# A change to a kernel

A Trainium2 kernel in raw Bass. Each change is traced through the code before it is run; then its result is given, and at the end why.

## The inputs

From the reference program:

~~~python
kernel_name = 'mk_prb_d1_jaxref_r4_bb15a5'
~~~

The reference program's inputs, by name, type and shape:

~~~text
L0_attn_x: float32 [2, 2048, 256]
L0_attn_w_down_q: float32 [128, 256]
L0_attn_w_down_kv: float32 [128, 256]
L0_attn_w_up_q: float32 [1024, 128]
L0_attn_w_up_k: float32 [1024, 128]
L0_attn_w_up_v: float32 [1024, 128]
L0_attn_w_out: float32 [256, 1024]
L0_attn_ln_scale: float32 [256]
L0_attn_ln_bias: float32 [256]
L0_ffn_router_w: float32 [256, 16]
L0_ffn_w_gate_up: float32 [16, 256, 512]
L0_ffn_w_down: float32 [16, 256, 256]
~~~

## The kernel

This version passes the check below. Parts that the changes do not touch are left out, as marked.

~~~python
from contextlib import ExitStack
import concourse.bass as bass
import numpy as np
from concourse import mybir
ALU = mybir.AluOpType
ACT = mybir.ActivationFunctionType
AX = mybir.AxisListType
F32 = mybir.dt.float32
F32R = mybir.dt.float32r
U32 = mybir.dt.uint32
P = 128
B, S, D = 2, 2048, 256
H, DH = 16, 64
E, F = 16, 256
LATENT = 128
TOKENS = B * S
TILES = TOKENS // P
CH = 512
CT = CH // P
KD = D // P
KT = S // P
# ... lines 22 to 24 left out
PAIRS = B * H // 2
CHOICES = 2
HD = DH // 2
QUARTERS = [(slice(DH * u + HD * odd, DH * u + HD * (odd + 1)), slice(DH * odd + HD * u, DH * odd + HD * (u + 1)))
            for u in range(2) for odd in range(2)]
SLOT_TILES = 80
assert SLOT_TILES >= CHOICES * TOKENS // P + E - 1
def need(eng, semaphore, value):
    if isinstance(value, int) and value <= 0:
        return
    eng.wait_ge(semaphore, value)
def within(n, total):
    return not isinstance(n, int) or 0 <= n < total
class Memory:
    def __init__(self, nc, ctx, whole):
        self.nc, self.ctx, self.whole = nc, ctx, whole
    def sb(self, name, shape, dtype=F32):
# ... lines 42 to 47 stand in the diff
            return ctx.enter_context(nc.semaphore(name))
        self.ahead_in = sem("ahead_in")
        self.latent_out = sem("latent_out")
        self.kept_v = [sem(f"kept_v{u}") for u in range(2)]
        self.experts_named = sem("experts_named")
        self.weighed = sem("weighed")
        self.dn_in = sem("dn_in")
        self.lo_done = sem("lo_done")
        self.stored = [sem(f"stored{u}") for u in range(4)]
        self.xt_set = sem("xt_set")
        self.y_set = sem("y_set")
# ... lines 59 to 64 stand in the diff
               cos_t, sin_t, cos_sb, sin_sb, both, before, earlier_sb, all_ones, wdq_sb, wdkv_sb, done):
    CHUNKS = TOKENS // CH
    AHEAD_OF_ROUTE = 2
# ... lines 68 to 70 left out
    PICKS = 6
# ... lines 72 to 75 left out
    with ExitStack() as ctx:
# ... lines 77 to 118 left out
        consts_set = m.sem("consts_set1")
# ... lines 120 to 153 left out
        def _(sp):
            def load(n):
                sp.dma_start(xn_all[:, tiles(n), :], x_t[n]).then_inc(x_loaded[n], 16)
            def load_down(n):
                sp.wait_ge(scattered[n], 16 * CHOICES * TILES // QUARTER)
                sp.wait_ge(norm2, TILES // QUARTER * (n + 1))
                experts = slice(E // QUARTER * n, E // QUARTER * (n + 1))
                sp.dma_start(dn_sb[:, experts, :, :], w_dn[:, experts, :, :]).then_inc(done.dn_in, 16)
            load(0)
            sp.dma_start(ident[:, :], identity).then_inc(ident_in, 16)
# ... lines 164 to 178 left out
            sp.dma_start(qk_first[:, :, :], w_qk[0]).then_inc(ahead_in, 16)
            for n in range(CHUNKS):
                sp.wait_ge(norm1, CT * (n + 1))
                experts = slice(E // CHUNKS * n, E // CHUNKS * (n + 1))
                sp.dma_start(gu_sb[:, experts, :, :], w_gu[:, experts, :, :]).then_inc(ahead_in, 16)
# ... lines 184 to 199 left out
        def _(dve):
            PER = 2 * CT + 1
            def statistics(n, src, moments, var_eps, small):
# ... lines 203 to 208 left out
                nc.vector.tensor_scalar(var_eps[:, tiles(n)], moments[:, tiles(n), 1], EPS, None, ALU.add).then_inc(small, 1)
# ... lines 210 to 219 left out
            def normalise2(n):
# ... lines 221 to 225 left out
                for j in range(CT):
                    t = CT * n + j
                    nc.vector.tensor_scalar(xn2[n % 2][:, j, :], xn_all[:, t, :], moments2[:, t, 0:1], rstd2[:, t:t + 1],
                                            ALU.subtract, ALU.mult).then_inc(norm2, 1)
            def scale_and_shift(n):
                need(dve, latent, 2 * (n - 1))
                for k in range(KD):
                    dve.wait_ge(turned2, KD * n + k + 1)
                    nc.vector.tensor_scalar(hT_c[n % 2][:, k, :], t_bank[2 + k][:, :], scale_sb[:, k:k + 1],
                                            bias_sb[:, k:k + 1], ALU.mult, ALU.add).then_inc(evac_h, 1)
            def pick(n):
                at, base = tiles(n), PICKS * n
# ... lines 238 to 264 left out
            def give_slots():
                dve.wait_ge(counted, 2)
                count, place = t_bank[1][:, 0:E], t_bank[0][:, :].rearrange("p (t e) -> p t e", e=E)
                at, picked = upto
# ... lines 269 to 337 left out
        def _(act):
# ... lines 339 to 350 left out
            def latents(n, order):
                part = latent_parts()[order][0]
                act.wait_ge(latent, 2 * n + order + 1)
                nc.scalar.activation(cT[:, part, CH * n:CH * (n + 1)], c_bank[part][:, :], ACT.Copy).then_inc(latent_out, 1)
# ... lines 355 to 380 left out
        def _(pool):
            PER = 2 * CT + 1
            def power1(n):
                pool.wait_ge(small1, PER * (n + 1))
                nc.gpsimd.tensor_tensor(rstd1[:, tiles(n)], var_eps1[:, tiles(n)], minus_half[:, tiles(n)], ALU.pow).then_inc(rstd1_set, 1)
            def power2(low, high):
                at = slice(CT * low, CT * high)
                pool.wait_ge(small2, PER * high)
                nc.gpsimd.tensor_tensor(rstd2[:, at], var_eps2[:, at], minus_half[:, at], ALU.pow).then_inc(rstd2_set, 1)
            def sum_choices(n):
                pool.wait_ge(picked_set, PICKS * (n + 1))
                for t in range(CT * n, CT * (n + 1)):
                    pool.wait_ge(before_set, t + 1)
                    nc.gpsimd.tensor_tensor(before[:, t + 1, :], before[:, t, :], both[:, t, :], ALU.add).then_inc(before_set, 1)
            nc.gpsimd.memset(minus_half[:, :], -0.5).then_inc(consts_set, 1)
            nc.gpsimd.memset(zeros[:, :], 0.0).then_inc(zeros_set, 1)
            nc.gpsimd.memset(all_ones[:, :], 1.0).then_inc(consts_set, 1)
            nc.gpsimd.memset(before[:, 0, :], 0.0).then_inc(before_set, 1)
            pool.wait_ge(consts_set, 2)
# ... lines 400 to 416 left out
            for k in range(CHOICES * TILES):
# ... lines 418 to 420 left out
                nc.gpsimd.indirect_dma_start(slot_rows, bass.IndirectOffsetOnAxis(ap=slots[:, choice, t:t + 1], axis=0),
                                             xn_all[:, t, :], None).then_inc(scattered[t // (TILES // QUARTER)], 16)
        @block.tensor
        def _(pe):
            def turn(n, src, done, evac, banks, turned):
                pe.wait_ge(done, CT * (n + 1))
                for k in range(KD):
                    need(pe, evac, KD * (n - 1) + k + 1)
                    for j in range(CT):
                        mm = nc.tensor.transpose(banks[k][:, j * P:(j + 1) * P], src[:, j, k * P:(k + 1) * P], ident[:, :])
                    mm.then_inc(turned, 1)
# ... lines 432 to 438 left out
            def router_logits(n):
                pe.wait_ge(evac_x, KD * (n + 1))
                need(pe, routed_out, n)
                for j in range(CT):
                    for k in range(KD):
                        mm = nc.tensor.matmul(c_bank[0][:, j * E:(j + 1) * E], xnT_c[n % 2][:, k, j * P:(j + 1) * P],
                                              router_sb[:, k, :], start=(k == 0), stop=(k == KD - 1))
                mm.then_inc(routed, 1)
            def latents(n, order):
                part, w = latent_parts()[order]
                pe.wait_ge(evac_h, KD * (n + 1))
                need(pe, latent_out, 2 * (n - 1) + order + 1)
                for k in range(KD):
                    mm = nc.tensor.matmul(c_bank[part][:, :], w[:, k, :], hT_c[n % 2][:, k, :], start=(k == 0), stop=(k == KD - 1))
                mm.then_inc(latent, 1)
            def count_choices():
                pe.wait_ge(consts_set, 2)
# ... lines 456 to 458 left out
                pe.wait_ge(before_set, TILES + 1)
                nc.tensor.matmul(t_bank[1][:, 0:E], all_ones[:, :], before[:, TILES, :], start=True, stop=True).then_inc(counted, 1)
                nc.tensor.matmul(t_bank[0][:, :], all_ones[:, :], before[:, 0:TILES, :].rearrange(flat), start=False, stop=True
                                 ).then_inc(counted, 1)
            def values(n):
                pe.wait_ge(latent_out, 2 * n + 1)
                for half in range(2):
                    for j in range(CT):
                        need(pe, v_out, VN * n + CT * half + j - 1)
                        nc.tensor.matmul(v_bank[j % 2][:, :], cT[:, 1, CH * n + j * P:CH * n + (j + 1) * P],
                                         wuv_sb[:, half * CH:(half + 1) * CH], start=True, stop=True).then_inc(v_done, 1)
# ... lines 470 to 493 left out
            for n in range(2, CHUNKS):
                latents(n, 0)
                latents(n, 1)
                if n + 1 < CHUNKS:
# ... lines 498 to 510 stand in the diff
    BY_VECTOR = 4
    AHEAD = 4
    with ExitStack() as ctx:
        m = Memory(nc, ctx, whole)
        dn_sb = xn_all[:, :, :].rearrange("p (e k) d -> p e k d", k=F // P)
        turned = [m.sb(f"turned{u}", [P, CH]) for u in range(2)]
        by_sin = [m.sb(f"by_sin{u}", [P, CH]) for u in range(2)]
        qk_sb = [qk_first, m.sb("qk_second", [P, 2, P])]
        hi = [m.sb(f"hi{u}", [P, CH], F32R) for u in range(DEEP)]
        lo = [m.sb(f"lo{u}", [P, CH], F32R) for u in range(DEEP)]
        rowsT = [m.sb(f"rowsT{u}", [P, KD, P]) for u in range(2)]
        work = m.sb("work", [P, 8, F])
# ... lines 523 to 530 stand in the diff
        cos_done = m.sem("cos_done")
        sin_done = m.sem("sin_done")
        sin_first = m.sem("sin_first")
        rot_done = m.sem("rot_done")
        hi_done = m.sem("hi_done")
        lo_done = done.lo_done
        stored = done.stored
        rows_in = [m.sem(f"rows_in{u}") for u in range(AHEAD)]
        xt_done = m.sem("xt_done")
        xt_set = done.xt_set
# ... lines 541 to 543 left out
        gt_done = m.sem("gt_done")
        gt_set = m.sem("gt_set")
        y_done = m.sem("y_done")
        y_set = done.y_set
        y_kept = done.y_kept
# ... lines 549 to 561 stand in the diff
        def _(sp):
            def load_rows(f):
                need(sp, xt_done, f - AHEAD + 1)
                sp.dma_start(rows[f % AHEAD][:, :], slot_rows.rearrange("(t p) d -> t p d", p=P)[f]).then_inc(rows_in[f % AHEAD], 16)
            def step(s, f):
# ... lines 567 to 573 left out
                if f is not None and 0 < f <= SLOT_TILES - AHEAD:
                    load_rows(f + AHEAD - 1)
                if 0 <= s - 1 < STEPS:
                    pair, part, at = place(s - 1)
                    sp.wait_ge(hi_done, s)
# ... lines 579 to 584 stand in the diff
            sp.wait_ge(done.weighed, 1)
            each(step)
            for u in range(DEEP):
                sp.wait_ge(stored[u], 32 * (STEPS // DEEP))
            for u in range(2):
                sp.wait_ge(y_kept[u], 16 * (SLOT_TILES // 2))
        @block.tensor
        def _(pe):
            pe.wait_ge(done.ahead_in, 16 * (TOKENS // CH + 3))
            pe.wait_ge(done.latent_out, 2 * (TOKENS // CH))
            def step(s, f):
                if f == 1:
                    pe.wait_ge(done.experts_named, 1)
                if f is not None and 0 <= f - 1 < SLOT_TILES:
                    gu_expert = pe.value_load(tile_expert[0:1, f - 1:f], min_val=0, max_val=E - 1)
                if f is not None and 0 <= f - 3 < SLOT_TILES:
                    dn_expert = pe.value_load(tile_expert[0:1, f - 3:f - 2], min_val=0, max_val=E - 1)
                if s < STEPS:
                    pair, part, _ = place(s)
# ... lines 604 to 607 left out
                    nc.tensor.matmul(pr_bank[s % BANKS][:, :], qk_sb[pair % 2][:, part, :],
                                     cT[:, part, S * sequence + CH * (s % 4):S * sequence + CH * (s % 4 + 1)],
# ... lines 610 to 612 left out
                if f < SLOT_TILES:
                    pe.wait_ge(rows_in[f % AHEAD], 16 * (f // AHEAD + 1))
                    need(pe, xt_set, f)
                    for k in range(KD):
                        mm = nc.tensor.transpose(xt_bank[:, P * k:P * (k + 1)], rows[f % AHEAD][:, P * k:P * (k + 1)], ident[:, :])
                    mm.then_inc(xt_done, 1)
                if 0 <= f - 1 < SLOT_TILES:
                    pe.wait_ge(xt_set, f)
                    need(pe, gated_set, f - 2)
                    for k in range(KD):
                        mm = nc.tensor.matmul(gu_bank[(f - 1) % 2][:, :], rowsT[(f - 1) % 2][:, k, :],
                                              gu_sb[:, bass.ds(gu_expert, 1), k, :].rearrange("p e f -> p (e f)"),
                                              start=(k == 0), stop=(k == KD - 1))
                    mm.then_inc(g_done, 1)
                if 0 <= f - 2 < SLOT_TILES:
                    pe.wait_ge(gated_set, f - 1)
                    need(pe, gt_set, f - 2)
                    for k in range(F // P):
                        mm = nc.tensor.transpose(gt_bank[:, P * k:P * (k + 1)], gated[f % 2][:, P * k:P * (k + 1)], ident[:, :])
                    mm.then_inc(gt_done, 1)
                if 0 <= f - 3 < SLOT_TILES:
                    if f == 3:
                        pe.wait_ge(done.dn_in, 16 * QUARTER)
                    pe.wait_ge(gt_set, f - 2)
                    need(pe, y_set, f - 3)
                    for k in range(F // P):
                        mm = nc.tensor.matmul(y_bank[:, 0:D], gatedT[(f - 3) % 2][:, k, :],
# ... lines 640 to 645 stand in the diff
                eng.wait_ge(sin_done, count - BY_VECTOR)
            else:
                need(eng, sin_first, count)
        @block.scalar
        def _(act):
            def load_first(n):
                to, rows_of = QUARTERS[n // 2]
                if n % 2 == 0:
                    act.dma_start(q_first[to, :, :].bitcast(F32), qk_scratch[0][rows_of, 0:2, 0:CH]).then_inc(q_early, 16)
                else:
                    act.dma_start(k_first[to, :, :].bitcast(F32), qk_scratch[0][rows_of, 2:4, :]).then_inc(k_early, 16)
            def step(s, f):
# ... lines 658 to 662 left out
                if s < STEPS:
                    act.wait_ge(pr_done, s + 1)
                    sine_done(act, s - 1)
                    for half in range(2):
                        to, at = slice(P // 2 * half, P // 2 * (half + 1)), slice(P // 2 * (1 - half), P // 2 * (2 - half))
                        nc.scalar.activation(turned[s % 2][to, :], pr_bank[s % BANKS][at, :], ACT.Copy).then_inc(flip_done, 1)
                if 0 <= s - 1 < STEPS:
                    v = (s - 1) % DEEP
                    if s == 1:
                        for half in range(2):
                            act.wait_ge(done.kept_v[half], 16 * (TOKENS // CH))
# ... lines 674 to 676 left out
                    nc.scalar.activation(hi[v][:, :], pr_bank[(s - 1) % BANKS][:, :], ACT.Copy).then_inc(hi_done, 1)
                if f is None:
                    return
                if 0 <= f - 1 < SLOT_TILES:
                    act.wait_ge(g_done, f)
                    need(act, gated_set, f - 2)
                    nc.scalar.activation(silu[(f - 1) % 2][:, :], gu_bank[(f - 1) % 2][:, 0:F], ACT.Silu).then_inc(silu_done, 1)
                if 0 <= f - 2 < SLOT_TILES:
                    act.wait_ge(gt_done, f - 1)
                    need(act, y_done, f - 3)
                    nc.scalar.activation(gatedT[f % 2][:, :, :], gt_bank[:, 0:F].rearrange("p (k t) -> p k t", t=P), ACT.Copy).then_inc(gt_set, 1)
                if 0 <= f - 3 < SLOT_TILES:
                    act.wait_ge(y_done, f - 2)
                    need(act, y_kept[(f - 3) % 2], 16 * ((f - 3) // 2))
                    nc.scalar.activation(y[(f - 3) % 2][:, :], y_bank[:, 0:D], ACT.Copy).then_inc(y_set, 1)
            each(step)
        @block.vector
        def _(dve):
            def sine(s):
                need(dve, rot_done, s - 1)
                nc.vector.tensor_tensor(by_sin[s % 2][:, :], turned[s % 2][:, :], sin_sb[:, place(s)[2]], ALU.mult).then_inc(sin_first, 1)
            def step(s, f):
                if 0 <= s - 1 < STEPS:
                    sine_done(dve, s)
                    dve.wait_ge(cos_done, s)
                    bank = pr_bank[(s - 1) % BANKS]
                    nc.vector.tensor_tensor(bank[:, :], bank[:, :], by_sin[(s - 1) % 2][:, :], ALU.add).then_inc(rot_done, 1)
                if f is not None and f < SLOT_TILES:
                    dve.wait_ge(xt_done, f + 1)
                    need(dve, g_done, f - 1)
                    nc.vector.tensor_copy(rowsT[f % 2][:, :, :], xt_bank[:, 0:D].rearrange("p (k t) -> p k t", t=P)).then_inc(xt_set, 1)
                if s < STEPS:
                    dve.wait_ge(flip_done, 2 * (s + 1))
                    nc.vector.tensor_tensor(pr_bank[s % BANKS][:, :], pr_bank[s % BANKS][:, :], cos_sb[:, place(s)[2]], ALU.mult).then_inc(cos_done, 1)
                    if s == 0:
                        sine(s)
                if 0 <= s - 1 < STEPS:
# ... lines 714 to 718 left out
                    nc.vector.tensor_tensor(lo[v][:, :], pr_bank[(s - 1) % BANKS][:, :], hi[v][:, :], ALU.subtract).then_inc(lo_done, 1)
                if f is not None and 0 <= f - 1 < SLOT_TILES:
                    dve.wait_ge(silu_done, f)
# ... lines 722 to 727 stand in the diff
            for s in range(BY_VECTOR, STEPS):
# ... lines 729 to 736 stand in the diff
    PLAIN = KT - 3
    ADDS = PLAIN
    HALF = KT // 2
# ... lines 740 to 751 stand in the diff
        probs = m.sb("probs", [P, 2 * KT, CH])
        pair_sum = m.sb("pair_sum", [P, 2, CH])
        sums = [m.sb(f"sums{n}", [P, 2, CH]) for n in range(2)]
        half_sum = m.sb("half_sum", [P, 2, CH])
        o_raw = m.sb("o_raw", [P, CH])
# ... lines 757 to 780 stand in the diff
        pv_done = m.sem("pv_done")
        o_out = m.sem("o_out")
        pair_done = m.sem("pair_done")
# ... lines 784 to 788 left out
        rsum_set = m.sem("rsum_set")
        norm_done = m.sem("norm_done")
        op_done = m.sem("op_done")
# ... lines 792 to 798 stand in the diff
        passed3, passed4 = m.sem("passed3"), m.sem("passed4")
        mixed = m.sem("mixed")
        def experts_ended(eng):
            for stored in done.stored:
                eng.wait_ge(stored, 32 * (PAIRS * 8 // len(done.stored)))
            for kept in done.y_kept:
                eng.wait_ge(kept, 16 * (SLOT_TILES // 2))
# ... lines 806 to 822 left out
        def _(sp):
            def load_q(pair, n):
                at = slice(CH * n, CH * (n + 1))
                for to, rows in QUARTERS:
                    sp.dma_start(q_hl[n][to, :, :].bitcast(F32), qk_scratch[pair][rows, 0:2, at]).then_inc(q_in[n], 16)
            def load_k(pair, w):
                for to, rows in QUARTERS:
                    sp.dma_start(k_hl[w][to, :, :].bitcast(F32), qk_scratch[pair][rows, 2:4, :]).then_inc(k_in[w], 16)
            def load_v(pair, w):
                b, pair_of_b = pair // PAIRS_B, pair % PAIRS_B
                for c in range(QC):
                    sp.dma_start(v_sb[w][:, :, CT * c:CT * (c + 1), :].rearrange("p h j d -> p h (j d)"),
                                 v_scratch[QC * b + c][:, bass.ds(2 * pair_of_b, 2), :, :].rearrange("p h j d -> p h (j d)")
# ... lines 836 to 846 stand in the diff
            load_w(0, 0)
            sp.dma_start(acc[:, :, :], x.rearrange("(t p) d -> p t d", p=P)).then_inc(acc_in, 16)
            load_k(1, 1)
            load_v(1, 1)
            load_w(1, 1)
            def turn(i, last):
                for w in range(2):
                    if last and w == 1:
                        return
                    for n in range(QC):
                        sp.wait_ge(s_done, KT * (2 * QC * i + QC * w + n + 1))
                        sp.sem_inc(passed4, 1)
                        load_q(2 * i + w + 1, n)
                    if not last:
                        sp.wait_ge(pv_done, KT * (2 * QC * i + QC * w + QC))
                        sp.sem_inc(passed4, 1)
# ... lines 863 to 865 left out
                        sp.sem_inc(passed4, 1)
# ... lines 867 to 883 left out
        def _(pe):
            def maxima(i, c, s):
                i, c = after(i, c)
                w, slot = c // QC, c % QC
                q, keys = P * (s // 4), CH * (s % 4)
                if s == 0 and slot == 0:
                    pe.wait_ge(k_in[w], K_LOAD * (i + 1))
# ... lines 891 to 901 stand in the diff
                                          start=True, stop=True)
                mm.then_inc(a_done, 1)
            def scores(g, c, s):
                w, slot = c // QC, c % QC
                keys = slice(P * s, P * (s + 1))
# ... lines 907 to 911 left out
                for k_part, q_part in ((0, 0), (1, 0), (0, 1)):
                    for u in range(2):
                        head = slice(DH * u, DH * (u + 1))
# ... lines 915 to 918 left out
                for u in range(2):
                    head = slice(DH * u, DH * (u + 1))
                    mm = nc.tensor.matmul(own(c, s)[:, u, :], ones_row[head, :], row_max[head, :], start=False, stop=True)
                mm.then_inc(s_done, 1)
            def values(g, i, c, s):
                w = c // QC
                if s == 0:
                    pe.wait_ge(exp_done, KT * (g + 1) - 1)
                    if c % QC == 0:
                        pe.wait_ge(v_in[w], V_LOAD * (i + 1))
                if s == KT - 1:
                    pe.wait_ge(exp_done, KT * (g + 1))
                for u in range(2):
                    mm = nc.tensor.matmul(own(c, 0)[DH * u:DH * (u + 1), 0, :], v_sb[w][:, u, s, :],
                                          probs[:, 2 * s + u, :], start=(s == 0), stop=(s == KT - 1))
                mm.then_inc(pv_done, 1)
            def denominators(g, c):
# ... lines 936 to 940 left out
                for u in range(2):
                    mm = nc.tensor.matmul(own(c, 0)[DH * u:DH * (u + 1), 1, :], ones_sum[:, :], sums[(c - 1) % 2][:, u, :],
                                          start=True, stop=True)
                mm.then_inc(l_done, 1)
            def maxima_rows(g, c):
                if isinstance(g, int) and g == -1:
                    pe.wait_ge(done.y_set, SLOT_TILES)
                    pe.wait_ge(consts_in, 48)
                    pe.wait_ge(consts_set, 1)
                    pe.wait_ge(blank_set, 2)
                pe.wait_ge(negmax_set, g + 2)
                need(pe, rsum_set, 3 * g - 2)
                for u in range(2):
                    mm = nc.tensor.matmul(own(c, 0)[DH * u:DH * (u + 1), 1, 0:P], neg_max[:, u, :], ident[:, :], start=True, stop=True)
                mm.then_inc(row_done, 1)
            def output(g, i, c):
# ... lines 957 to 960 left out
                if ends:
                    pe.wait_ge(max_done, KT * GROUPS)
                    for u in range(22):
                        head = slice(DH * (u % 2), DH * (u % 2 + 1))
                        nc.tensor.matmul(a_bank[0][:, u % 2, :], q_hl[QC - 1][head, 0, 0:P], k_hl[1][head, 0, 0:CH], start=True, stop=True)
                pe.wait_ge(norm_done, g)
                for t in range(CT):
                    if ends and t == CT // 2:
                        mm.then_inc(op_half, 1)
                    for u in range(2):
                        q = P * t + DH * u
                        mm = nc.tensor.matmul(own(c, 1)[DH * u:DH * (u + 1), t // 2, D * (t % 2):D * (t % 2 + 1)],
                                              normed[:, q:q + DH], w_pair[w][:, :], start=True, stop=True)
# ... lines 974 to 984 stand in the diff
                        values(g, i, c, s)
                    if s == 1 and within(g - 1, GROUPS):
                        denominators(g, c)
                    if s == 5 and within(g + 1, GROUPS):
                        maxima_rows(g, c)
                    if s == 8 and within(g - 1, GROUPS):
# ... lines 991 to 993 left out
        def _(act):
            def group(g, i, c):
# ... lines 996 to 1000 left out
                for s in range(KT):
# ... lines 1002 to 1006 left out
                    act.wait_ge(s_done, KT * g + s + 1)
                    nc.scalar.activation(probs[:, 2 * s:2 * s + 2, :], own(c, s)[:, :, :], ACT.Exp, scale=SCALE
                                         ).then_inc(exp_done, 1)
                if isinstance(g, int) and g == 0:
                    act.wait_ge(acc_in, 16)
                    act.wait_ge(keep_set, 2)
                    for t in range(TILES):
                        nc.scalar.activation(acc[:, t, :], acc[:, t, :], ACT.Identity, bias=keep_shift[:, t:t + 1],
                                             scale=keep_scale[:, t:t + 1]).then_inc(acc_set, 1)
                act.wait_ge(pv_done, KT * (g + 1))
                need(act, norm_done, g)
                nc.scalar.activation(o_raw[:, :], own(c, 0)[:, 0, :], ACT.Copy).then_inc(o_out, 1)
# ... lines 1019 to 1031 stand in the diff
                                        ).then_inc(max_done, 1)
            def negate_maxima(g):
                dve.wait_ge(max_done, KT * (g + 2))
                need(dve, row_done, g + 1)
                nc.vector.tensor_reduce(neg_max[:, :, 0:CT], maxes[:, :, :, :], AX.X, ALU.max, negate=True
                                        ).then_inc(negmax_set, 1)
            def invert(g, c):
                dve.wait_ge(l_done, g)
# ... lines 1040 to 1045 left out
                if within(g, GROUPS):
                    dve.wait_ge(exp_done, KT * (g + 1))
                nc.vector.transpose(own(c, 1)[:, 0, :].rearrange("p (b j) -> p b j", j=32),
                                    l_inv[:, :].unsqueeze(2).broadcast_to([P, CH // 32, 32])).then_inc(rsum_set, 1)
            def normalise(g, c):
                dve.wait_ge(rsum_set, 3 * g)
                need(dve, op_done, g - 1)
                nc.vector.tensor_tensor(normed[:, :], own(c, 1)[:, 0, :], o_raw[:, :], ALU.mult).then_inc(norm_done, 1)
            def spread_rows(g, c):
                if isinstance(g, int) and g == -1:
                    dve.wait_ge(consts_in, 48)
# ... lines 1057 to 1061 left out
            def sum_last(g, n):
                if n == 0:
                    need(dve, add_done, ADDS * g)
                    dve.wait_ge(exp_done, KT * (g + 1))
# ... lines 1066 to 1069 left out
                nc.vector.tensor_tensor(pair_sum[:, :, :], first, second, ALU.add).then_inc(pair_done, 1)
            def sum_half(g, low, high):
                for s in range(low, high):
                    dve.wait_ge(exp_done, KT * g + s + 1)
                    need(dve, half_done, s - HALF - 1)
                    first = probs[:, 2 * HALF:2 * HALF + 2, :] if s == HALF + 1 else half_sum[:, :, :]
                    nc.vector.tensor_tensor(half_sum[:, :, :], first, probs[:, 2 * s:2 * s + 2, :], ALU.add).then_inc(half_done, 1)
            def add_output(g, i, c):
                i1, c1 = (i, c - 1) if c > 0 else (i - 1, PER - 1)
                tile = TILES // B * (i1 // (PAIRS_B // 2)) + CT * (c1 % QC)
                at = acc[:, bass.ds(tile, CT), :]
                if isinstance(g, int) and g == GROUPS:
                    need(dve, acc_done3, g - 1)
                    dve.wait_ge(mixed, g)
                    for half, ready, added in ((0, (op_half, 1), acc_half), (1, (op_done, g), acc_done3)):
                        at = acc[:, tile + CT // 2 * half:tile + CT // 2 * (half + 1), :].rearrange("p t d -> p (t d)")
                        dve.wait_ge(*ready)
                        nc.vector.tensor_tensor(at, own(c, 1)[:, half, :], at, ALU.add).then_inc(added, 1)
# ... lines 1088 to 1091 left out
                nc.vector.tensor_tensor(at, own(c, 1)[:, :, :].rearrange("p b (t n) -> p (b t) n", n=D), at, ALU.add).then_inc(acc_done3, 1)
            def mix_experts(g, i, c):
                choice, tile = c % 2, CT * i + c // 2
                if isinstance(g, int) and g == 0:
                    dve.wait_ge(acc_set, TILES)
# ... lines 1097 to 1099 left out
                at = acc[:, bass.ds(tile, 1), :].rearrange("p t d -> p (t d)")
                nc.vector.scalar_tensor_tensor(at, y_in[choice][:, :], weights[:, choice, bass.ds(tile, 1)], at, ALU.mult, ALU.add
                                               ).then_inc(mixed, 1)
# ... lines 1103 to 1111 stand in the diff
                if within(g - 1, GROUPS):
                    invert(g, c)
                    normalise(g, c)
                if final(g):
                    sum_half(g, HALF + 4, KT)
                if within(g + 1, GROUPS):
# ... lines 1118 to 1128 left out
        def _(pool):
            def group(g, i, c):
# ... lines 1131 to 1137 left out
                pool.sem_inc(passed3, 1)
# ... lines 1139 to 1143 left out
                for n in range(1, plain + 1):
                    if n < plain:
                        pool.wait_ge(exp_done, KT * g + n + 1)
                        term = probs[:, 2 * n:2 * n + 2, :]
                    elif final(g):
                        pool.wait_ge(half_done, KT - HALF - 1)
# ... lines 1150 to 1152 left out
                        term = pair_sum[:, :, :]
                    if n > 1:
                        pool.wait_ge(add_done, ADDS * g + n - 1)
# ... lines 1156 to 1163 stand in the diff
    def scratch(name, shape):
        return nc.dram_tensor(name, shape, F32).ap()
    v_scratch = scratch("v_scratch", (TOKENS // CH, P, H, CT, DH))
    qk_scratch = scratch("qk_scratch", (PAIRS, P, 4, S))
    slot_rows = scratch("slot_rows", (SLOT_TILES * P, D))
    y_rows = scratch("y_rows", (SLOT_TILES * P, D))
    with ExitStack() as ctx:
        a_bank, s_bank = [[ctx.enter_context(nc.psum_tensor(f"{name}_bank{n}", [P, 2, CH], F32)) for n in range(2)] for name in "as"]
        banks = [bank[:, n, :] for bank in a_bank + s_bank for n in range(2)]
        done = Done(nc, ctx)
        block = ctx.enter_context(nc.Block())
        maxes = ctx.enter_context(nc.sbuf_tensor("maxes", [P, 2, CT, 4], F32))
        slots = ctx.enter_context(nc.sbuf_tensor("slots", [P, CHOICES, TILES], U32))
        weights = ctx.enter_context(nc.sbuf_tensor("weights", [P, CHOICES, TILES], F32))
        moments1 = ctx.enter_context(nc.sbuf_tensor("moments1", [P, TILES, 2], F32))
        rstd1 = ctx.enter_context(nc.sbuf_tensor("rstd1", [P, TILES], F32))
        with ExitStack() as lent:
            wuv_sb = lent.enter_context(nc.sbuf_tensor("wuv_sb", [P, H * DH], F32))
            assert H * DH == 2 * CH
            tables = [lent.enter_context(nc.sbuf_tensor(f"table{n}", [P, TILES, E], F32)) for n in range(5)]
            before = lent.enter_context(nc.sbuf_tensor("before", [P, TILES + 1, E], F32))
            wdq_sb, wdkv_sb = [lent.enter_context(nc.sbuf_tensor(f"{n}_sb", [P, KD, LATENT], F32)) for n in ("wdq", "wdkv")]
            earlier_sb = lent.enter_context(nc.sbuf_tensor("earlier_sb", [P, P], F32))
            all_ones = lent.enter_context(nc.sbuf_tensor("all_ones", [P, P], F32))
# ... lines 1188 to 1193 stand in the diff
            tile_expert = inner.enter_context(nc.sbuf_tensor("tile_expert", [1, SLOT_TILES], mybir.dt.int32))
            ident = inner.enter_context(nc.sbuf_tensor("ident", [P, P], F32))
            cos_sb = inner.enter_context(nc.sbuf_tensor("cos_sb", [P, S], F32))
            sin_sb = inner.enter_context(nc.sbuf_tensor("sin_sb", [P, S], F32))
            gu_sb = inner.enter_context(nc.sbuf_tensor("gu_sb", [P, E, KD, 2 * F], F32))
            qk_first = inner.enter_context(nc.sbuf_tensor("qk_first", [P, 2, P], F32))
            phase_norm(nc, block, ctx, banks, x, wdq, wdkv, wuv, router, ln_scale, ln_bias, identity, iota, earlier, iota_tiles,
                       w_qk, w_gu, w_dn, v_scratch, slot_rows, cT, slots, weights, tile_expert, ident, qk_first,
# ... lines 1202 to 1210 stand in the diff
    cos = np.concatenate([np.cos(freqs), np.cos(freqs)], -1)[:, ::2]
    sin = np.concatenate([np.sin(freqs), np.sin(freqs)], -1)[:, ::2]
    c, s = cos.T.astype(np.float32), sin.T.astype(np.float32)
# ... lines 1214 to 1251 left out
~~~

## The check

Each version is built for the chip and then run in the instruction-level simulator with its race detector on. The run must end, and the outputs must be finite and agree with the reference within bounds. A version can fail by a data race, a semaphore race, a deadlock, NaN or inf, wrong values, a read of memory that it has not written, or a refusal by the build. The simulator fills memory that was never written with NaN and refuses most reads of bytes that still belong to an earlier tile.

## Change 1, to the kernel above

~~~diff
--- before.py
+++ after.py
@@ -42,6 +42,19 @@
         return self.ctx.enter_context(self.nc.sbuf_tensor(name, shape, dtype))
     def sem(self, name):
         return self.whole.enter_context(self.nc.semaphore(name))
+class Constants:
+    def __init__(self, nc, ctx):
+        def sb(name, shape, dtype=F32):
+            return ctx.enter_context(nc.sbuf_tensor(name, shape, dtype))
+        self.ident = sb("ident3", [P, P])
+        self.mask_sb = sb("mask_sb", [P, CT, P])
+        self.ones_row = sb("ones_row", [P, P], F32R)
+        self.ones_sum = sb("ones_sum", [P, DH])
+        self.neg_max = sb("neg_max", [P, 2, DH])
+        self.row_max = sb("row_max", [P, CH], F32R)
+        self.keep_scale = sb("keep_scale", [P, TILES])
+        self.keep_shift = sb("keep_shift", [P, TILES])
+    SIZE = P + CT * P + P + DH + 2 * DH + CH + 2 * TILES
 class Done:
     def __init__(self, nc, ctx):
         def sem(name):
@@ -59,6 +72,14 @@
         self.y_kept = [sem(f"y_kept{u}") for u in range(2)]
         self.q_early = sem("q_early")
         self.k_early = sem("k_early")
+        self.a_done = sem("a_done")
+        self.max_done = sem("max_done")
+        self.blank_set = sem("blank_set")
+        self.keep_set = sem("keep_set")
+        self.mask_clear = sem("mask_clear")
+        self.consts_set = sem("consts_set")
+        self.consts_in = sem("consts_in")
+        self.passed = sem("passed")
 def phase_norm(nc, block, whole, banks, x, wdq, wdkv, wuv, router, ln_scale, ln_bias, identity, iota, earlier, iota_tiles,
                w_qk, w_gu, w_dn, v_scratch, slot_rows, cT, slots, weights, tile_expert, ident, qk_first,
                chosen, upto, xn_all, moments1, rstd1, wuv_sb, gu_sb,
@@ -498,13 +519,16 @@
                     turn2(n + 1)
                 values(n)
 def phase_experts(nc, block, whole, banks, w_qk, cos_sb, sin_sb, slot_rows, y_rows, qk_scratch,
-                  cT, tile_expert, ident, qk_first, xn_all, gu_sb, q_first, k_first, q_early, k_early, done):
+                  cT, tile_expert, ident, qk_first, xn_all, gu_sb, q_first, k_first, q_early, k_early, done,
+                  a_bank, maxes, constants, moments1, rstd1, identity, row_mask):
     STEPS = PAIRS * 8
     FIRST = 4
     DRAIN = 4
-    assert 2 * (STEPS - FIRST - DRAIN) == 3 * SLOT_TILES
+    MIXED = STEPS - FIRST - DRAIN
+    ALONE = SLOT_TILES - MIXED * 3 // 5 - DRAIN // 2
+    assert MIXED % 5 == 0 and ALONE + 4 >= KT // 2 + 1
     DEEP = len(done.stored)
-    BANKS = 3
+    BANKS = 4
     QUARTER = 4
     EARLY_AT = FIRST + 16
     EARLY_BY = 3
@@ -523,8 +547,8 @@
         silu, gated, y = ([work[:, 2 * n + u, :] for u in range(2)] for n in range(3))
         gatedT = [work[:, 6 + u, :].rearrange("p (k t) -> p k t", t=P) for u in range(2)]
         rows = [m.sb(f"rows{u}", [P, D]) for u in range(AHEAD)]
-        pr_bank = [banks[2], banks[3], banks[1]]
-        xt_bank, gu_bank, gt_bank, y_bank = banks[0], banks[4:6], banks[6], banks[7]
+        pr_bank, gu_bank, xt_bank = banks[0:BANKS], banks[4:6], banks[7]
+        gt_bank, y_bank = banks[6][:, 0:F], banks[6][:, F:F + D]
         w_in = [m.sem(f"w_in{u}") for u in range(2)]
         pr_done = m.sem("pr_done")
         flip_done = m.sem("flip_done")
@@ -549,13 +573,18 @@
         def tile_of(s):
             if s < FIRST:
                 return None
-            if s >= STEPS - DRAIN:
-                return SLOT_TILES + s - (STEPS - DRAIN) if s < STEPS else None
-            k, r = divmod(s - FIRST, 3)
-            return (2 * k, None, 2 * k + 1)[r]
+            if s >= STEPS:
+                return SLOT_TILES - ALONE + s - STEPS
+            k, r = divmod(s - FIRST, 5)
+            if s >= FIRST + MIXED:
+                return (3 * k, None, 3 * k + 1, None)[r]
+            return (3 * k, None, 3 * k + 1, None, 3 * k + 2)[r]
         def each(step):
-            for s in range(STEPS + 1):
+            for s in range(STEPS + ALONE + 4):
                 step(s, tile_of(s))
+        def first_maxima(s):
+            at = 2 * (s - STEPS - 1)
+            return range(at, at + 2) if 0 <= at < KT else ()
         def place(s):
             return s // 8, s % 8 // 4, slice(CH * (s % 4), CH * (s % 4 + 1))
         @block.sync
@@ -579,6 +608,13 @@
                     sp.dma_start(qk_scratch[pair][:, 2 * part, at], hi[(s - 1) % DEEP][:, :].bitcast(F32)).then_inc(stored[(s - 1) % DEEP], 16)
                     sp.wait_ge(lo_done, s)
                     sp.dma_start(qk_scratch[pair][:, 2 * part + 1, at], lo[(s - 1) % DEEP][:, :].bitcast(F32)).then_inc(stored[(s - 1) % DEEP], 16)
+                if s == STEPS + 3:
+                    sp.wait_ge(done.mask_clear, 1)
+                    sp.sem_inc(done.passed, 1)
+                    sp.dma_start(constants.ident[:, :], identity).then_inc(done.consts_in, 16)
+                    for u in range(2):
+                        sp.dma_start(constants.mask_sb[DH * u:DH * u + CT, :, :], row_mask.rearrange("m (t q) -> m t q", q=P)
+                                     ).then_inc(done.consts_in, 16)
                 if f is not None and 0 <= f - 4:
                     sp.wait_ge(y_set, f - 3)
                     sp.dma_start(y_rows.rearrange("(t p) d -> t p d", p=P)[f - 4], y[f % 2][:, :]).then_inc(y_kept[f % 2], 16)
@@ -640,6 +676,18 @@
                                               dn_sb[:, bass.ds(dn_expert, 1), k, :].rearrange("p e d -> p (e d)"),
                                               start=(k == 0), stop=(k == F // P - 1))
                     mm.then_inc(y_done, 1)
+                for n in first_maxima(s):
+                    if n == 0:
+                        pe.wait_ge(lo_done, STEPS)
+                        pe.wait_ge(q_early, 16 * len(QUARTERS))
+                        pe.wait_ge(k_early, 16 * len(QUARTERS))
+                    need(pe, done.max_done, n - 1)
+                    q, keys = P * (n // 4), CH * (n % 4)
+                    for u in range(2):
+                        head = slice(DH * u, DH * (u + 1))
+                        mm = nc.tensor.matmul(a_bank[n % 2][:, u, :], q_first[head, 0, q:q + P], k_first[head, 0, keys:keys + CH],
+                                              start=True, stop=True)
+                    mm.then_inc(done.a_done, 1)
             each(step)
         def sine_done(eng, count):
             if count > BY_VECTOR:
@@ -722,6 +770,16 @@
                     need(dve, gt_done, f - 2)
                     nc.vector.tensor_tensor(gated[(f - 1) % 2][:, :], silu[(f - 1) % 2][:, :], gu_bank[(f - 1) % 2][:, F:2 * F], ALU.mult
                                             ).then_inc(gated_set, 1)
+                if s == STEPS + 1:
+                    nc.vector.memset(constants.neg_max[:, :, :], 0.0).then_inc(done.blank_set, 1)
+                    nc.vector.memset(constants.ones_sum[:, :], 1.0).then_inc(done.blank_set, 1)
+                    nc.vector.tensor_scalar(constants.keep_scale[:, :], rstd1[:, :], 1.0, None, ALU.add).then_inc(done.keep_set, 1)
+                    nc.vector.scalar_tensor_tensor(constants.keep_shift[:, :], moments1[:, :, 0], -1.0, rstd1[:, :], ALU.mult, ALU.mult
+                                                   ).then_inc(done.keep_set, 1)
+                for n in first_maxima(s):
+                    dve.wait_ge(done.a_done, n + 1)
+                    nc.vector.tensor_reduce(maxes[:, :, n // 4, n % 4:n % 4 + 1], a_bank[n % 2][:, :, :], AX.X, ALU.max
+                                            ).then_inc(done.max_done, 1)
             each(step)
         @block.gpsimd
         def _(pool):
@@ -729,8 +787,11 @@
                 pool.wait_ge(flip_done, 2 * (s + 1))
                 need(pool, rot_done, s - 1)
                 nc.gpsimd.tensor_tensor(by_sin[s % 2][:, :], turned[s % 2][:, :], sin_sb[:, place(s)[2]], ALU.mult).then_inc(sin_done, 1)
+            pool.wait_ge(lo_done, STEPS)
+            nc.gpsimd.memset(constants.mask_sb[:, :, :], 0.0).then_inc(done.mask_clear, 1)
+            nc.gpsimd.memset(constants.ones_row[:, :].bitcast(F32), 1.0).then_inc(done.consts_set, 1)
 def phase_attention(nc, block, whole, a_bank, s_bank, maxes, x, identity, row_mask, w_out, qk_scratch, v_scratch, y_rows, slots, weights, moments1, rstd1, out,
-                    q_first, k_first, q_early, k_early, done):
+                    q_first, k_first, q_early, k_early, done, constants):
     GROUPS = PAIRS * QC
     PER = 2 * QC
     PAIRS_B = PAIRS // B
@@ -740,12 +801,13 @@
     Q_LOAD, K_LOAD, V_LOAD = 64, 64, 16 * QC
     with ExitStack() as ctx:
         m = Memory(nc, ctx, whole)
+        m.sb("place_of_constants", [P, Constants.SIZE])
         q_hl = [q_first] + [m.sb(f"q_hl{n}", [P, 2, CH], F32R) for n in range(1, QC)]
         k_hl = [k_first, m.sb("k_second", [P, 2, S], F32R)]
         v_sb = [m.sb(f"v_sb{w}", [P, 2, KT, DH]) for w in range(2)]
         acc = m.sb("acc", [P, TILES, D])
-        keep_scale = m.sb("keep_scale", [P, TILES])
-        keep_shift = m.sb("keep_shift", [P, TILES])
+        ident, mask_sb, ones_row, ones_sum = constants.ident, constants.mask_sb, constants.ones_row, constants.ones_sum
+        neg_max, row_max, keep_scale, keep_shift = constants.neg_max, constants.row_max, constants.keep_scale, constants.keep_shift
         slot_now = [m.sb(f"slot_now{n}", [P, 1], U32) for n in range(CHOICES)]
         y_in = [m.sb(f"y_in{n}", [P, D]) for n in range(CHOICES)]
         w_pair = [m.sb(f"w_pair{w}", [P, D]) for w in range(2)]
@@ -757,24 +819,18 @@
         l_turned = m.sb("l_turned", [P, CH // 32, 32])
         l_inv = m.sb("l_inv", [P, CH // 32])
         normed = m.sb("normed", [P, CH])
-        neg_max = m.sb("neg_max", [P, 2, DH])
-        row_max = m.sb("row_max", [P, CH], F32R)
-        ident = m.sb("ident3", [P, P])
-        mask_sb = m.sb("mask_sb", [P, CT, P])
-        ones_row = m.sb("ones_row", [P, P], F32R)
-        ones_sum = m.sb("ones_sum", [P, DH])
-        consts_in = m.sem("consts_in")
-        consts_set = m.sem("consts_set")
-        blank_set = m.sem("blank_set")
-        mask_clear = m.sem("mask_clear")
+        consts_in = done.consts_in
+        consts_set = done.consts_set
+        blank_set = done.blank_set
+        mask_clear = done.mask_clear
         q_in = [q_early] + [m.sem(f"q_in{n}") for n in range(1, QC)]
         k_in = [k_early, m.sem("k_in1")]
         v_in = [m.sem(f"v_in{w}") for w in range(2)]
         w_in = [m.sem(f"w_in3_{w}") for w in range(2)]
         s_done = m.sem("s_done")
         exp_done = m.sem("exp_done")
-        a_done = m.sem("a_done")
-        max_done = m.sem("max_done")
+        a_done = done.a_done
+        max_done = done.max_done
         negmax_set = m.sem("negmax_set")
         row_done = m.sem("row_done")
         row_set = m.sem("row_set")
@@ -792,7 +848,7 @@
         acc_done3 = m.sem("acc_done3")
         out_done = m.sem("out_done")
         acc_in = m.sem("acc_in")
-        keep_set = m.sem("keep_set")
+        keep_set = done.keep_set
         acc_set = m.sem("acc_set")
         slot_set = m.sem("slot_set")
         fetched = [m.sem(f"fetched{n}") for n in range(CHOICES)]
@@ -836,11 +892,6 @@
                                  ).then_inc(v_in[w], 16)
             def load_w(pair, w):
                 sp.dma_start(w_pair[w][:, :], w_out.rearrange("(h p) n -> h p n", p=P)[pair % PAIRS_B]).then_inc(w_in[w], 16)
-            sp.dma_start(ident[:, :], identity).then_inc(consts_in, 16)
-            sp.wait_ge(mask_clear, 1)
-            sp.sem_inc(passed4, 1)
-            for u in range(2):
-                sp.dma_start(mask_sb[DH * u:DH * u + CT, :, :], row_mask.rearrange("m (t q) -> m t q", q=P)).then_inc(consts_in, 16)
             for n in (1, 2, 3):
                 load_q(0, n)
             load_v(0, 0)
@@ -891,11 +942,6 @@
                 if s == 0:
                     pe.wait_ge(q_in[slot], Q_LOAD * (2 * i + w + 1))
                 need(pe, max_done, KT * (PER * i + c) + s - 1)
-                if isinstance(i, int) and i == 0 and c == 0 and s == 0:
-                    pe.wait_ge(done.lo_done, PAIRS * 8 - 2)
-                    pe.wait_ge(done.xt_set, SLOT_TILES)
-                if isinstance(i, int) and i == 0 and c == 0 and s == 1:
-                    pe.wait_ge(done.lo_done, PAIRS * 8)
                 for u in range(2):
                     head = slice(DH * u, DH * (u + 1))
                     mm = nc.tensor.matmul(a_bank[s % 2][:, u, :], q_hl[slot][head, 0, q:q + P], k_hl[w][head, 0, keys:keys + CH],
@@ -974,11 +1020,11 @@
                 mm.then_inc(op_done, 1)
             def group(g, i, c):
                 for s in range(KT):
-                    if within(g + 1, GROUPS) and s < KT - 1:
+                    if within(g, GROUPS - 1) and s < KT - 1:
                         maxima(i, c, s)
                     if within(g, GROUPS):
                         scores(g, c, s)
-                if within(g + 1, GROUPS):
+                if within(g, GROUPS - 1):
                     maxima(i, c, KT - 1)
                 for s in range(KT):
                     if within(g, GROUPS):
@@ -1019,13 +1065,6 @@
             rolled(act, group)
         @block.vector
         def _(dve):
-            def blank():
-                experts_ended(dve)
-                nc.vector.memset(neg_max[:, :, :], 0.0).then_inc(blank_set, 1)
-                nc.vector.memset(ones_sum[:, :], 1.0).then_inc(blank_set, 1)
-                dve.wait_ge(blank_set, 2)
-                nc.vector.tensor_scalar(keep_scale[:, :], rstd1[:, :], 1.0, None, ALU.add).then_inc(keep_set, 1)
-                nc.vector.scalar_tensor_tensor(keep_shift[:, :], moments1[:, :, 0], -1.0, rstd1[:, :], ALU.mult, ALU.mult).then_inc(keep_set, 1)
             def maxima(g, s):
                 dve.wait_ge(a_done, KT * (g + 1) + s + 1)
                 nc.vector.tensor_reduce(maxes[:, :, s // 4, s % 4:s % 4 + 1], a_bank[s % 2][:, :, :], AX.X, ALU.max
@@ -1103,9 +1142,8 @@
             def group(g, i, c):
                 if within(g + 1, GROUPS):
                     for s in range(KT):
-                        maxima(g, s)
-                        if isinstance(g, int) and g == -1 and s == KT // 2:
-                            blank()
+                        if within(g, GROUPS):
+                            maxima(g, s)
                     negate_maxima(g)
                 if final(g):
                     sum_half(g, HALF + 1, HALF + 4)
@@ -1156,8 +1194,6 @@
                     nc.gpsimd.tensor_tensor(total[:, :, :], probs[:, 0:2, :] if n == 1 else total[:, :, :], term, ALU.add
                                             ).then_inc(add_done, 1)
             experts_ended(pool)
-            nc.gpsimd.memset(mask_sb[:, :, :], 0.0).then_inc(mask_clear, 1)
-            nc.gpsimd.memset(ones_row[:, :].bitcast(F32), 1.0).then_inc(consts_set, 1)
             rolled(pool, group)
 def program(nc, x, wdq, wdkv, w_qk, wuv, w_out, ln_scale, ln_bias, router, w_gu, w_dn,
             identity, iota, earlier, iota_tiles, row_mask, cos_t, sin_t, out):
@@ -1188,6 +1224,8 @@
         q_first = ctx.enter_context(nc.sbuf_tensor("q_first", [P, 2, CH], F32R))
         k_first = ctx.enter_context(nc.sbuf_tensor("k_first", [P, 2, S], F32R))
         q_early, k_early = done.q_early, done.k_early
+        with ExitStack() as lent:
+            constants = Constants(nc, lent)
         with ExitStack() as inner:
             cT = inner.enter_context(nc.sbuf_tensor("cT", [P, 2, TOKENS], F32))
             xn_all = inner.enter_context(nc.sbuf_tensor("xn_all", [P, TILES, D], F32))
@@ -1202,9 +1240,10 @@
                        tables[0:CHOICES], tables[2:4], xn_all, moments1, rstd1, wuv_sb, gu_sb,
                        cos_t, sin_t, cos_sb, sin_sb, tables[4], before, earlier_sb, all_ones, wdq_sb, wdkv_sb, done)
             phase_experts(nc, block, ctx, banks, w_qk, cos_sb, sin_sb, slot_rows, y_rows, qk_scratch,
-                          cT, tile_expert, ident, qk_first, xn_all, gu_sb, q_first, k_first, q_early, k_early, done)
+                          cT, tile_expert, ident, qk_first, xn_all, gu_sb, q_first, k_first, q_early, k_early, done,
+                          a_bank, maxes, constants, moments1, rstd1, identity, row_mask)
         phase_attention(nc, block, ctx, a_bank, s_bank, maxes, x, identity, row_mask, w_out, qk_scratch, v_scratch, y_rows, slots, weights, moments1, rstd1, out,
-                        q_first, k_first, q_early, k_early, done)
+                        q_first, k_first, q_early, k_early, done, constants)
 def rotary_tables():
     inv_freq = 1.0 / 10000.0 ** (np.arange(0, DH, 2, dtype=np.float32) / DH)
     freqs = np.outer(np.arange(S, dtype=np.float32), inv_freq)
~~~

### Trace

1. The diff, hunk by hunk.
- `Constants`: eight SBUF tensors, `SIZE` 1536 floats per partition.
- `Done`: eight semaphores moved in or new (`a_done`, `max_done`, `blank_set`, `keep_set`, `mask_clear`, `consts_set`, `consts_in`, `passed`).
- `phase_experts`: new arguments, `MIXED`, `ALONE`, `BANKS` 3 to 4.
- PSUM map: `pr_bank` is banks 0..3, `gu_bank` 4 and 5, `xt_bank` 7, and `gt_bank` and `y_bank` are the two halves of bank 6.
- `tile_of`, `each`, `first_maxima`: new step schedule.
- sync: constant loads at `s == STEPS + 3`.
- tensor: first maxima matmuls into `a_bank` from `q_first`, `k_first`.
- vector: memsets and keep tensors at `s == STEPS + 1`, first maxima reductions.
- gpsimd: mask and `ones_row` memsets after `lo_done`.
- attention: `place_of_constants`, aliases, removed loads, removed waits, group -1 maxima skipped.
- `program`: `constants` allocated and released before `inner`.

2. Schedule by hand. `STEPS` = 16*8 = 128, `MIXED` = 120, `ALONE` = 80 - 72 - 2 = 6. The asserts hold: 120 % 5 = 0 and 10 >= 9. For s=4..123 the tiles run 0..71; s=124 gives (k=24, r=0) 72, s=126 gives 73; s=128 gives 74, s=133 gives 79, s=137 gives 83. `range(138)` ends at 137. So f takes 0..83 once each, and the store for `f - 4` ends at tile 79. Are steps past 128 guarded? The printed bodies use `s < STEPS` and `0 <= s - 1 < STEPS`. The schedule is complete.

3. First maxima. `at = 2 * (s - 129)`: s=129 gives n=0,1; s=136 gives 14,15; s=137 gives 16, which is not below 16. PE at n=0 waits for `lo_done` 128, `q_early` 64 and `k_early` 64 (eight loads of 16, four on each). n=1 has no wait beyond that; n=2 needs `max_done` 1, the reduction of n=0 that read `a_bank[0]`; n=15 needs 14. DVE n waits for `a_done` n+1. With `lo_done` 128 the last reader of `pr_bank` is finished, so banks 0..3 are free. Counts reach 16 each.

4. Do attention's counts continue from 16? At group -1 DVE skips maxima and `negate_maxima` waits for `max_done` 16. At g=0 PE issues maxima for group 1 with base 16, and DVE waits for `a_done` 16 + s + 1. `within(g, GROUPS - 1)` covers g=0..62, as `within(g + 1, GROUPS)` did apart from -1. They match.

5. Constants' bytes: 512+2048+512+256+512+2048+128+128 = 6144 = 1536*4. The lent space is reused by `cT` (32 KiB). In attention `place_of_constants` is the first allocation after `k_first`, so it holds the same 6144 bytes. Who still reads `cT` when these are written? PE matmuls for s=127, done at `pr_done` 128. DVE at s=127 waited for `flip_done` 256, which ACT posts after `pr_done` 128; its writes at s=129 follow. Pool waits for `lo_done` 128, and SP waits for `mask_clear`. `keep_scale` and `keep_shift` read `moments1` and `rstd1`, which live in `ctx`, and not the memset outputs, so the dropped `blank_set` wait guards no read. `consts_in` is 3*16 = 48, as waited. These accesses are ordered.

6. Removed waits. DVE's `experts_ended` and SP's `mask_clear` wait go from attention. SP's experts block still ends with waits on `stored` and `y_kept`, so its loads are safe. `consts_in` 48 no longer implies that the expert stores ended. Does another line protect ACT's first write of `probs` and DVE's first `pair_sum`? Lines 996 to 1000 are left out, so this stays open. PE still waits for `done.y_set` 80 before writing the score banks.

7. Banks 0..3 at the start. `pr_bank[0]` is bank 0 at s=0, where bank 2 was used. PE waits for `ahead_in` and `latent_out`; whether `t_bank[0]`, read by `give_slots`, is bank 0, and which waits stand in lines 604 to 607, is not printed. No finding here.

8. Bank 6 holds transposes in columns 0..255 and expert outputs in 256..511: 512 fp32, exactly 2 KiB. Does `start=(k == 0)` of the output group harm the transposes? It clears bits, not data, and the two output matmuls are adjacent on PE, with no transpose between them. Values are safe on that count.

9. Is access to bank 6 by two engines ordered? PE at f=10: `pe.wait_ge(gated_set, 9)`, `need(pe, gt_set, 8)`, transposes of tile 8 into the low half, `gt_done` 9. Next, for tile 7: `pe.wait_ge(gt_set, 8)`, `need(pe, y_set, 7)`, then matmuls into the high half. `gt_set` 8 is already met, being the evacuation of tile 7's transposes. ACT at f=10: `act.wait_ge(gt_done, 9)`, `need(act, y_done, 7)`, which was met at PE f=9, then it reads the low half of bank 6 across 128 partitions. So `gt_done` 9 releases ACT's read while PE's next instructions write the same bank. Nothing orders them: PE's write would need `gt_set` 9, or ACT's read `y_done` 8, and neither is waited for.

10. The other pairing. ACT at f=9 copies tile 6 from `y_bank` after `y_done` 7 and posts `y_set` 7. PE at f=10 transposes tile 8 into bank 6 after `gated_set` 9 and `gt_set` 8. `gated_set` 9 comes through `silu_done` 9, which ACT issues at f=9 before its gt and y copies; `gt_set` 8 also precedes the y copy. So PE's write can meet ACT's read of y. The first pair occurs from f=3: transposes of tile 1, then output of tile 0 while ACT reads tile 1's transposes.

11. Is this a hazard when the bytes are disjoint? The Trainium skill's PSUM page puts the collision at bank × 32-partition quadrant, raised for a TensorE write against a ScalarE read even at disjoint columns, with readers getting wrong data. In the version before, these were banks 6 and 7, so the waits sufficed. The other printed users of one bank by two engines, such as `silu_done` before DVE's gu read and `hi_done` before DVE's lo read, have a wait between them. The new sharing does not.

12. Weighing. Schedule, counts, constants' overlay and group bookkeeping come out right. The fault met first is the bank 6 conflict, recurring at nearly every tile from f=3 on any natural timing. It depends on the race check treating a bank as the unit, which the check's wording suggests; byte ranges alone are clean. The unprinted ACT and DVE guards after step 6 are a lesser possible race. The forecast is a data race in the form of a PSUM bank conflict between PE and ACT on bank 6.

Verdict before the run: it fails with a data race (chance of passing: 36 in 100).

### Result

The version failed with a data race.

~~~text
PsumBankConflict: PSUM bank conflict (core 0): Activation READ(s_bank1) and the earlier PE WRITE(s_bank1) both use PSUM bank 6, partitions 0-31, and nothing orders them: the earlier instruction is PE instruction #334 and engine Activation is only synchronized with PE instructions through #332.
Prior Instruction I-2711 :  PE Matmult out=[dt.float32@s_bank1_set+256:[[1024, 128], [1, 256]]] in=[dt.float32@xn_all_set:R[PE_tmp_2709][[8192, 128], [1, 256]], dt.float32@work_set+1664:[[2048, 128], [1, 128]]] start_tensor_calc=False stop_tensor_calc=True tile_size=(128, 128) tile_position=(0, 0)  update:S[y_done]++1
Current Instruction I-7607 : ACT Activation wait:S[gt_done]>=2 out=[dt.float32@work_set+1792:[[2048, 128], [1, 256]]] in=[dt.float32@s_bank1_set:[[1024, 128], [1, 256]], 0, 1, 0] func=ActivationFunctionType.Copy  update:S[gt_set]++1
~~~

## Trying a fix

Steps 9 and 10 found this. Prior I-2711 is tile 0's output matmul at `s_bank1`+256, current I-7607 tile 1's copy after `gt_done` 2, both in bank 6 at f = 3. PE must wait for `gt_set` before outputs and for `y_set` before transposes; banks 0..3 are taken.

~~~diff
--- before.py
+++ after.py
@@ -664,4 +664,5 @@
                     pe.wait_ge(gated_set, f - 1)
                     need(pe, gt_set, f - 2)
+                    need(pe, y_set, f - 3)
                     for k in range(F // P):
                         mm = nc.tensor.transpose(gt_bank[:, P * k:P * (k + 1)], gated[f % 2][:, P * k:P * (k + 1)], ident[:, :])
@@ -670,5 +671,5 @@
                     if f == 3:
                         pe.wait_ge(done.dn_in, 16 * QUARTER)
-                    pe.wait_ge(gt_set, f - 2)
+                    pe.wait_ge(gt_set, min(f - 1, SLOT_TILES))
                     need(pe, y_set, f - 3)
                     for k in range(F // P):
~~~

ACT's copy of tile f - 2 now precedes the output matmuls of tile f - 3, and its copy of tile f - 4 precedes the transposes of tile f - 2. At f = 82 the count is capped at 80. ACT's transpose copy needs only PE work issued before the new wait, so no cycle shows. The main risk is a race that this fault hid, likely around the guards in left-out lines after `experts_ended(dve)` went. Chance of passing: 70 in 100.

The patched version passed the check.

The run confirms both added waits together, not each alone; the patched version was not run on a chip. It cures the fault: each engine's use of bank 6 now follows the other's. It gives up the overlap of PE's outputs for tile f - 3 with ACT's transpose copy of tile f - 2, and of PE's transposes with ACT's copy of y. The race that the forecast guessed at in left-out lines did not show.

## Why change 1 failed

The deciding rule is in the message and the Trainium skill's PSUM page: two engines may not touch one bank and quadrant unordered, even at disjoint columns. By that page an overlap on a chip raises an error and mostly gives the reader wrong data, so the fault is not one of the simulator alone (no version was run on a chip).

Before the change the same waits sufficed because transposes and outputs had separate banks, 6 and 7; each wait had to guard one tile only.

The trace in hindsight. The forecast was right. Step 9 decided it, and step 10's "The first pair occurs from f=3" names exactly the reported pair. One clause of step 12 is unsupported: the check's wording names a data race and says nothing of banks, so before the run the bank as the unit rested on the skill page alone. The result settles that doubt.

Step 11's `hi_done` before the lo read rests on left-out lines. Steps 6 and 7 also stop at left-out lines. The patched version leaves out `experts_ended(dve)` and the `mask_clear` wait in attention, as the change does, and keeps bank 0 as `pr_bank[0]` at s=0. Its pass shows no race at either place in the simulator.

Step 10's second pairing, PE's transposes against ACT's copy of y, was not reported; the message names one pair only, and the second pairing first arises a step later, at f = 4. The patch orders it with `need(pe, y_set, f - 3)`, but no run tested that wait alone.

To carry over. When a change packs two PSUM tiles into one bank on the same 32-partition quadrants, recheck the waits between any two different engines that touch them, reads included, as if both tiles were the same memory, because waits that each guard one tile do not order one tile's write against the other's read.
